# Prefetch schedule for per-batch transposed inputs on the Activation DMA queue, in a pipelined two-layer cross-attention kernel

A Trainium2 kernel in raw Bass, reviewed for correctness before it was run.

## The reference

~~~python
import numpy as np
import jax
import jax.numpy as jnp
def _softmax(x, axis=-1):
    return jax.nn.softmax(x, axis=axis)
def _gelu(x):
    return jax.nn.gelu(x, approximate=True)
def _silu(x):
    return jax.nn.silu(x)
def _sigmoid(x):
    return jax.nn.sigmoid(x)
def _layernorm(x, axis=-1, eps=1e-05):
    m = jnp.mean(x, axis=axis, keepdims=True)
    v = jnp.var(x, axis=axis, keepdims=True)
    return (x - m) / jnp.sqrt(v + eps)
def _scatter_add(tgt, idx, src, axis=0):
    return tgt.at[idx].add(src)
def _segment_sum(src, seg, n):
    return jax.ops.segment_sum(src, seg, n)
kernel_name = 'mk_xattn_seq_d2_seqx_r8_737aa5'
def setup_inputs(seed: int=0):
    np.random.seed(seed)
    _w = jnp.asarray
    def _rec_inputs():
        import jax
        import jax.numpy as jnp
        _rk = jax.random.key(seed)
        x = 7.22e-05 + 1 * jax.random.normal(jax.random.fold_in(_rk, 1), (16, 128, 256), jnp.float32)
        _lenS = 128 - jax.random.randint(jax.random.fold_in(_rk, 7), (16,), 0, max(1, 128 // 4) + 1, jnp.int32)
        _lenS2 = 128 - jax.random.randint(jax.random.fold_in(_rk, 8), (16,), 0, max(1, 128 // 4) + 1, jnp.int32)
        _ctx_2048P = jax.random.normal(jax.random.fold_in(_rk, 11), (16, 16, 256), jnp.float32)
        _ctx_2048c = jax.random.dirichlet(jax.random.fold_in(_rk, 511), 0.3 * jnp.ones((16,), jnp.float32), (16, 128))
        _ctx_2048t = jnp.einsum('bsk,bkd->bsd', _ctx_2048c, _ctx_2048P)
        _ctx_2048t = _ctx_2048t * jax.lax.rsqrt(jnp.mean(jnp.square(_ctx_2048t)) + 1e-12) * 0.953939
        ctx_2048 = 4.13588e-05 + 0.999923 * (_ctx_2048t + 0.3 * jax.random.normal(jax.random.fold_in(_rk, 611), (16, 128, 256), jnp.float32))
        _validS = jnp.arange(128)[None, :] < _lenS[:, None]
        _validS2 = jnp.arange(128)[None, :] < _lenS2[:, None]
        _causal = jnp.tril(jnp.ones((128, 128), dtype=bool))
        mask_Bx1xSxS2_ff0 = jnp.where(jnp.ones((16, 1, 128, 128), dtype=bool), 0.0, -1000000000.0).astype(jnp.float32)
        return (x, ctx_2048, mask_Bx1xSxS2_ff0)
    x, ctx_2048, mask_Bx1xSxS2_ff0 = _rec_inputs()
    def _L0_xattn_setup():
        import jax, jax.numpy as jnp
        import numpy as np
        H = 256
        NH = 32
        KVH = 8
        HD = H // NH
        GROUPS = NH // KVH
        EPS = 1e-06
        B, L, S = (4, 128, 128)
        def _gqa_forward(hidden_state, encoder_hidden_state, encoder_attention_mask, Wq, bq, Wk, bk, Wv, bv, Wo, bo, gamma, beta):
            b, l, _ = hidden_state.shape
            s = encoder_hidden_state.shape[1]
            q = hidden_state @ Wq + bq
            k = encoder_hidden_state @ Wk + bk
            v = encoder_hidden_state @ Wv + bv
            q = q.reshape(b, l, KVH, GROUPS, HD).transpose(0, 2, 3, 1, 4)
            k = k.reshape(b, s, KVH, HD).transpose(0, 2, 1, 3)
            v = v.reshape(b, s, KVH, HD).transpose(0, 2, 1, 3)
            scale = 1.0 / jnp.sqrt(jnp.asarray(HD, q.dtype))
            scores = jnp.einsum('bkgld,bksd->bkgls', q, k) * scale
            scores = scores + encoder_attention_mask[:, :, None, :, :]
            attn = jax.nn.softmax(scores, axis=-1)
            out = jnp.einsum('bkgls,bksd->bkgld', attn, v)
            out = out.transpose(0, 3, 1, 2, 4).reshape(b, l, H)
            out = out @ Wo + bo
            x = out + hidden_state
            mu = jnp.mean(x, axis=-1, keepdims=True)
            var = jnp.var(x, axis=-1, keepdims=True)
            return (x - mu) * jax.lax.rsqrt(var + EPS) * gamma + beta
        key = jax.random.key(seed)
        ks = jax.random.split(key, 12)
        sd = 0.02
        return {'hidden_state': jax.random.normal(ks[0], (B, L, H), jnp.float32), 'encoder_hidden_state': jax.random.normal(ks[1], (B, S, H), jnp.float32), 'encoder_attention_mask': jnp.zeros((B, 1, L, S), jnp.float32), 'Wq': jax.random.normal(ks[2], (H, H), jnp.float32) * sd, 'bq': jnp.zeros((H,), jnp.float32), 'Wk': jax.random.normal(ks[3], (H, KVH * HD), jnp.float32) * sd, 'bk': jnp.zeros((KVH * HD,), jnp.float32), 'Wv': jax.random.normal(ks[4], (H, KVH * HD), jnp.float32) * sd, 'bv': jnp.zeros((KVH * HD,), jnp.float32), 'Wo': jax.random.normal(ks[5], (H, H), jnp.float32) * sd, 'bo': jnp.zeros((H,), jnp.float32), 'gamma': jnp.ones((H,), jnp.float32), 'beta': jnp.zeros((H,), jnp.float32)}
    _L0_xattn_all = _L0_xattn_setup()
    _L0_xattn_in = {k: v for k, v in _L0_xattn_all.items() if k in ('Wq', 'bq', 'Wk', 'bk', 'Wv', 'bv', 'Wo', 'bo', 'gamma', 'beta')}
    del _L0_xattn_all
    def _L1_xattn_setup():
        import jax, jax.numpy as jnp
        import numpy as np
        H = 256
        NH = 32
        KVH = 8
        HD = H // NH
        GROUPS = NH // KVH
        EPS = 1e-06
        B, L, S = (4, 128, 128)
        def _gqa_forward(hidden_state, encoder_hidden_state, encoder_attention_mask, Wq, bq, Wk, bk, Wv, bv, Wo, bo, gamma, beta):
            b, l, _ = hidden_state.shape
            s = encoder_hidden_state.shape[1]
            q = hidden_state @ Wq + bq
            k = encoder_hidden_state @ Wk + bk
            v = encoder_hidden_state @ Wv + bv
            q = q.reshape(b, l, KVH, GROUPS, HD).transpose(0, 2, 3, 1, 4)
            k = k.reshape(b, s, KVH, HD).transpose(0, 2, 1, 3)
            v = v.reshape(b, s, KVH, HD).transpose(0, 2, 1, 3)
            scale = 1.0 / jnp.sqrt(jnp.asarray(HD, q.dtype))
            scores = jnp.einsum('bkgld,bksd->bkgls', q, k) * scale
            scores = scores + encoder_attention_mask[:, :, None, :, :]
            attn = jax.nn.softmax(scores, axis=-1)
            out = jnp.einsum('bkgls,bksd->bkgld', attn, v)
            out = out.transpose(0, 3, 1, 2, 4).reshape(b, l, H)
            out = out @ Wo + bo
            x = out + hidden_state
            mu = jnp.mean(x, axis=-1, keepdims=True)
            var = jnp.var(x, axis=-1, keepdims=True)
            return (x - mu) * jax.lax.rsqrt(var + EPS) * gamma + beta
        key = jax.random.key(seed)
        ks = jax.random.split(key, 12)
        sd = 0.02
        return {'hidden_state': jax.random.normal(ks[0], (B, L, H), jnp.float32), 'encoder_hidden_state': jax.random.normal(ks[1], (B, S, H), jnp.float32), 'encoder_attention_mask': jnp.zeros((B, 1, L, S), jnp.float32), 'Wq': jax.random.normal(ks[2], (H, H), jnp.float32) * sd, 'bq': jnp.zeros((H,), jnp.float32), 'Wk': jax.random.normal(ks[3], (H, KVH * HD), jnp.float32) * sd, 'bk': jnp.zeros((KVH * HD,), jnp.float32), 'Wv': jax.random.normal(ks[4], (H, KVH * HD), jnp.float32) * sd, 'bv': jnp.zeros((KVH * HD,), jnp.float32), 'Wo': jax.random.normal(ks[5], (H, H), jnp.float32) * sd, 'bo': jnp.zeros((H,), jnp.float32), 'gamma': jnp.ones((H,), jnp.float32), 'beta': jnp.zeros((H,), jnp.float32)}
    _L1_xattn_all = _L1_xattn_setup()
    _L1_xattn_in = {k: v for k, v in _L1_xattn_all.items() if k in ('Wq', 'bq', 'Wk', 'bk', 'Wv', 'bv', 'Wo', 'bo', 'gamma', 'beta')}
    del _L1_xattn_all
    return {'x': x, 'ctx_2048': ctx_2048, 'mask_Bx1xSxS2_ff0': mask_Bx1xSxS2_ff0, 'L0_xattn_Wq': _L0_xattn_in['Wq'], 'L0_xattn_bq': _L0_xattn_in['bq'], 'L0_xattn_Wk': _L0_xattn_in['Wk'], 'L0_xattn_bk': _L0_xattn_in['bk'], 'L0_xattn_Wv': _L0_xattn_in['Wv'], 'L0_xattn_bv': _L0_xattn_in['bv'], 'L0_xattn_Wo': _L0_xattn_in['Wo'], 'L0_xattn_bo': _L0_xattn_in['bo'], 'L0_xattn_gamma': _L0_xattn_in['gamma'], 'L0_xattn_beta': _L0_xattn_in['beta'], 'L1_xattn_Wq': _L1_xattn_in['Wq'], 'L1_xattn_bq': _L1_xattn_in['bq'], 'L1_xattn_Wk': _L1_xattn_in['Wk'], 'L1_xattn_bk': _L1_xattn_in['bk'], 'L1_xattn_Wv': _L1_xattn_in['Wv'], 'L1_xattn_bv': _L1_xattn_in['bv'], 'L1_xattn_Wo': _L1_xattn_in['Wo'], 'L1_xattn_bo': _L1_xattn_in['bo'], 'L1_xattn_gamma': _L1_xattn_in['gamma'], 'L1_xattn_beta': _L1_xattn_in['beta']}
def reference(x, ctx_2048, mask_Bx1xSxS2_ff0, L0_xattn_Wq, L0_xattn_bq, L0_xattn_Wk, L0_xattn_bk, L0_xattn_Wv, L0_xattn_bv, L0_xattn_Wo, L0_xattn_bo, L0_xattn_gamma, L0_xattn_beta, L1_xattn_Wq, L1_xattn_bq, L1_xattn_Wk, L1_xattn_bk, L1_xattn_Wv, L1_xattn_bv, L1_xattn_Wo, L1_xattn_bo, L1_xattn_gamma, L1_xattn_beta):
    import jax
    import jax.numpy as jnp
    def _L0_xattn_ref(hidden_state, encoder_hidden_state, encoder_attention_mask, Wq, bq, Wk, bk, Wv, bv, Wo, bo, gamma, beta):
        import jax, jax.numpy as jnp
        import numpy as np
        H = 256
        NH = 32
        KVH = 8
        HD = H // NH
        GROUPS = NH // KVH
        EPS = 1e-06
        B, L, S = (4, 128, 128)
        def _gqa_forward(hidden_state, encoder_hidden_state, encoder_attention_mask, Wq, bq, Wk, bk, Wv, bv, Wo, bo, gamma, beta):
            b, l, _ = hidden_state.shape
            s = encoder_hidden_state.shape[1]
            q = hidden_state @ Wq + bq
            k = encoder_hidden_state @ Wk + bk
            v = encoder_hidden_state @ Wv + bv
            q = q.reshape(b, l, KVH, GROUPS, HD).transpose(0, 2, 3, 1, 4)
            k = k.reshape(b, s, KVH, HD).transpose(0, 2, 1, 3)
            v = v.reshape(b, s, KVH, HD).transpose(0, 2, 1, 3)
            scale = 1.0 / jnp.sqrt(jnp.asarray(HD, q.dtype))
            scores = jnp.einsum('bkgld,bksd->bkgls', q, k) * scale
            scores = scores + encoder_attention_mask[:, :, None, :, :]
            attn = jax.nn.softmax(scores, axis=-1)
            out = jnp.einsum('bkgls,bksd->bkgld', attn, v)
            out = out.transpose(0, 3, 1, 2, 4).reshape(b, l, H)
            out = out @ Wo + bo
            x = out + hidden_state
            mu = jnp.mean(x, axis=-1, keepdims=True)
            var = jnp.var(x, axis=-1, keepdims=True)
            return (x - mu) * jax.lax.rsqrt(var + EPS) * gamma + beta
        return _gqa_forward(hidden_state, encoder_hidden_state, encoder_attention_mask, Wq, bq, Wk, bk, Wv, bv, Wo, bo, gamma, beta)
    def _L1_xattn_ref(hidden_state, encoder_hidden_state, encoder_attention_mask, Wq, bq, Wk, bk, Wv, bv, Wo, bo, gamma, beta):
        import jax, jax.numpy as jnp
        import numpy as np
        H = 256
        NH = 32
        KVH = 8
        HD = H // NH
        GROUPS = NH // KVH
        EPS = 1e-06
        B, L, S = (4, 128, 128)
        def _gqa_forward(hidden_state, encoder_hidden_state, encoder_attention_mask, Wq, bq, Wk, bk, Wv, bv, Wo, bo, gamma, beta):
            b, l, _ = hidden_state.shape
            s = encoder_hidden_state.shape[1]
            q = hidden_state @ Wq + bq
            k = encoder_hidden_state @ Wk + bk
            v = encoder_hidden_state @ Wv + bv
            q = q.reshape(b, l, KVH, GROUPS, HD).transpose(0, 2, 3, 1, 4)
            k = k.reshape(b, s, KVH, HD).transpose(0, 2, 1, 3)
            v = v.reshape(b, s, KVH, HD).transpose(0, 2, 1, 3)
            scale = 1.0 / jnp.sqrt(jnp.asarray(HD, q.dtype))
            scores = jnp.einsum('bkgld,bksd->bkgls', q, k) * scale
            scores = scores + encoder_attention_mask[:, :, None, :, :]
            attn = jax.nn.softmax(scores, axis=-1)
            out = jnp.einsum('bkgls,bksd->bkgld', attn, v)
            out = out.transpose(0, 3, 1, 2, 4).reshape(b, l, H)
            out = out @ Wo + bo
            x = out + hidden_state
            mu = jnp.mean(x, axis=-1, keepdims=True)
            var = jnp.var(x, axis=-1, keepdims=True)
            return (x - mu) * jax.lax.rsqrt(var + EPS) * gamma + beta
        return _gqa_forward(hidden_state, encoder_hidden_state, encoder_attention_mask, Wq, bq, Wk, bk, Wv, bv, Wo, bo, gamma, beta)
    x = _L0_xattn_ref(x, ctx_2048, mask_Bx1xSxS2_ff0, L0_xattn_Wq, L0_xattn_bq, L0_xattn_Wk, L0_xattn_bk, L0_xattn_Wv, L0_xattn_bv, L0_xattn_Wo, L0_xattn_bo, L0_xattn_gamma, L0_xattn_beta)
    x = _L1_xattn_ref(x, ctx_2048, mask_Bx1xSxS2_ff0, L1_xattn_Wq, L1_xattn_bq, L1_xattn_Wk, L1_xattn_bk, L1_xattn_Wv, L1_xattn_bv, L1_xattn_Wo, L1_xattn_bo, L1_xattn_gamma, L1_xattn_beta)
    return x
_drawn_inputs = setup_inputs
def setup_inputs(seed=0):
    import zlib
    import numpy as np
    out = dict(_drawn_inputs(seed))
    spreads = {'L0_xattn_bq': (0.0, 0.8),
     'L0_xattn_bk': (0.0, 0.8),
     'L0_xattn_bv': (0.0, 0.1),
     'L0_xattn_bo': (0.0, 0.1),
     'L0_xattn_gamma': (1.0, 0.2),
     'L0_xattn_beta': (0.0, 0.1),
     'L1_xattn_bq': (0.0, 0.8),
     'L1_xattn_bk': (0.0, 0.8),
     'L1_xattn_bv': (0.0, 0.1),
     'L1_xattn_bo': (0.0, 0.1),
     'L1_xattn_gamma': (1.0, 0.2),
     'L1_xattn_beta': (0.0, 0.1)}
    factors = {'L0_xattn_Wq': 8.0, 'L0_xattn_Wk': 8.0, 'L1_xattn_Wq': 8.0, 'L1_xattn_Wk': 8.0}
    for name, (base, spread) in spreads.items():
        noise = np.random.default_rng([zlib.crc32(name.encode()), seed]).standard_normal(out[name].shape)
        drawn = base * np.exp(spread * noise) if base else spread * noise
        out[name] = jnp.asarray(drawn.astype(out[name].dtype))
    for name, factor in factors.items():
        out[name] = (out[name] * factor).astype(out[name].dtype)
    return out
~~~

## The kernel before

This version deadlocked:

~~~text
DeadlockException: Deadlock detected!
simulate(): machine quiescent with 64 timeline(s) still parked — deadlock:
  core 0 I-1097: parked on SemWait { wait: SyncWait { sync_type: semaphore, id: 160, ant_name: Some("qkv_projected"), wait_mode: sem_ge_imm, wait_value: Some(5), wait_reg: None }, receive_overhead_ns: 4 }
  core 0 I-2289: parked on SemWait { wait: SyncWait { sync_type: semaphore, id: 167, ant_name: Some("scores_ready"), wait_mode: sem_ge_imm, wait_value: Some(4), wait_reg: None }, receive_overhead_ns: 7 }
  core 0 I-2291: parked on DeviceAcquire { device: Engine { engine: DVE, component: WAIT_STAGE }, role: OTHER, parts: DeviceParts { mask: 65535, mode: 0 } }
  core 0 I-2293: parked on DeviceAcquire { device: Engine { engine: DVE, component: WAIT_STAGE }, role: OTHER, parts: DeviceParts { mask: 65535, mode: 0 } }
  core 0 I-2295: parked on DeviceAcquire { device: Engine { engine: DVE, component: WAIT_STAGE }, role: OTHER, parts: DeviceParts { mask: 65535, mode: 0 } }
  core 0 I-2296: parked on DeviceAcquire { device: Engine { engine: DVE, component: WAIT_STAGE }, role: OTHER, parts: DeviceParts { mask: 65535, mode: 0 } }
  core 0 I-2298: parked on DeviceAcquire { device: Engine { engine: DVE, component: WAIT_STAGE }, role: OTHER, parts: DeviceParts { mask: 65535, mode: 0 } }
  core 0 I-2300: parked on DeviceAcquire { device: Engine { engine: DVE, component: WAIT_STAGE }, role: OTHER, parts: DeviceParts { mask: 65535, mode: 0 } }
[cut]
~~~

~~~python
from contextlib import ExitStack
import concourse.bass as bass
import numpy as np
from concourse import mybir
F32 = mybir.dt.float32
BF16 = mybir.dt.bfloat16
I32 = mybir.dt.int32
ALU = mybir.AluOpType
ACT = mybir.ActivationFunctionType
AX = mybir.AxisListType
P = 128
LAYERS, BATCH, L, S, D = 2, 16, 128, 128, 256
HEADS, KV, HD = 32, 8, 8
GROUP = HEADS // KV
KT = D // P
UNITS = LAYERS * BATCH
PARTS = 3
TERM_ROWS = PARTS * PARTS * HD
STACK_ROWS = TERM_ROWS + PARTS
RING = 4
HALF = KV // 2
KVD = KV * HD
SCALE = float(HD) ** -0.5
EPS = 1e-6
TWO_ONES = float(np.array([0x3F803F80], np.uint32).view(np.float32)[0])
LAG = 15
AHEAD = 4
V_AHEAD = 1
V_BEHIND = AHEAD - V_AHEAD
X_GROUP = 2
S_BANKS = 3
MAXT_STEPS, FLIP_STEPS, NORM_STEPS, LN_STEPS = 3, 4, 4, 4
STACK_DMAS = 2
EARLY = 3
LEAD = KT * D
VW = 4 * HD
def live(u):
    return 0 <= u < UNITS
def place(u):
    return u // BATCH, u % BATCH
def reads_before(u):
    return 6 * min(u, BATCH) + 4 * max(u - BATCH, 0)
def need(engine, sem, count):
    if count > 0:
        engine.wait_ge(sem, count)
def cross_attention(nc, x, inputs, mask, lead, w_q1, w_kv, w_o, rows, out):
    with ExitStack() as ctx:
        def sb(name, shape, dt):
            return ctx.enter_context(nc.sbuf_tensor(name, shape, dt))
        def sem(name):
            return ctx.enter_context(nc.semaphore(name))
        def sems(name, count):
            return [sem(f"{name}{n}") for n in range(count)]
        q_scratch = nc.dram_tensor("q_scratch", (UNITS, PARTS, P, KT * L), BF16).ap()
        k_scratch = nc.dram_tensor("k_scratch", (BATCH, LAYERS, HD, PARTS, KV * S), BF16).ap()
        x_sb = sb("x_sb", [P, BATCH, D], F32)
        in_sb = sb("in_sb", [P, BATCH, 2, KT, L], F32)
        mask_sb = sb("mask_sb", [P, BATCH, S], F32)
        lead_sb = sb("lead_sb", [P, LEAD + LAYERS * KT + 1], F32)
        wq1_sb = sb("wq1_sb", [P, LEAD], F32)
        wkv_sb = sb("wkv_sb", [P, KT, 2, LAYERS * KVD], F32)
        wo_sb = sb("wo_sb", [P, LAYERS, KT, D], F32)
        bq_scaled = sb("bq_scaled", [P, LAYERS * KT], F32)
        bv_sb = sb("bv_sb", [P, LAYERS, KVD], F32)
        rows_sb = sb("rows_sb", [P, LAYERS, 3 * D], F32)
        identf = sb("identf", [P, P], F32)
        awake = sb("awake", [P, 4 * P], BF16)
        qT = sb("qT", [P, 2, KT * L], F32)
        kT = sb("kT", [P, 2, S], F32)
        q_rest = sb("q_rest", [P, 2, KT * L], F32)
        k_rest = sb("k_rest", [P, 2, S], F32)
        q_parts = sb("q_parts", [P, 2, PARTS, KT * L], BF16)
        k_parts = sb("k_parts", [P, 2, PARTS, S], BF16)
        q_stack = sb("q_stack", [P, RING, HEADS, L], BF16)
        k_stack = sb("k_stack", [P, RING, KV, S], BF16)
        row_max = sb("row_max", [P, 2, HEADS], F32)
        max_parts = sb("max_parts", [PARTS * HEADS, 2, L], BF16)
        v_ones = sb("v_ones", [P, RING, KV * VW + 2 * HD], F32)
        v_later = sb("v_later", [P, BATCH, KV * VW + 2 * HD], F32)
        probs = sb("probs", [P, 2, KV, GROUP * L], F32)
        o_sb = sb("o_sb", [P, 16 * VW], F32)
        recip = sb("recip", [P, HEADS], F32)
        attn = sb("attn", [P, D], F32)
        attnT = sb("attnT", [P, KT, L], F32)
        x_bo = sb("x_bo", [P, D], F32)
        z = sb("z", [P, D], F32)
        stats = sb("stats", [P, 6], F32)
        mean_var = sb("mean_var", [P, 2], F32)
        var_eps = sb("var_eps", [P, 1], F32)
        minus_half = sb("minus_half", [P, 1], F32)
        rstd = sb("rstd", [P, 1], F32)
        normed = sb("normed", [P, D], F32)
        scaled = sb("scaled", [P, D], F32)
        y = sb("y", [P, 2, D], F32)
        mask_sum = sb("mask_sum", [P, HEADS], F32)
        mask_any = sb("mask_any", [1, 1], F32)
        mask_flag = sb("mask_flag", [1, 1], I32)
        def bank(name):
            return ctx.enter_context(nc.psum_tensor(name, [P, 512], F32))
        s_bank = [bank(f"s_bank{n}") for n in range(S_BANKS)]
        t_bank = [bank("t_bank0"), bank("t_bank1")]
        oT_bank = bank("oT_bank")
        qkv_bank = bank("qkv_bank")
        misc_bank = bank("misc_bank")
        maxT_ps = misc_bank[0:HEADS, 0:L]
        rest_ps = misc_bank[0:HEADS, L:2 * L]
        proj_ps = misc_bank[:, 0:D]
        def project_bank(u):
            return {1: t_bank[0], 2: t_bank[1], 3: oT_bank}.get(u, qkv_bank)
        lead_loaded = sem("lead_loaded")
        wq1_loaded = sem("wq1_loaded")
        wkv_loaded = sem("wkv_loaded")
        bv_loaded = sem("bv_loaded")
        rows_loaded = sems("rows_loaded", LAYERS)
        wo_loaded = sems("wo_loaded", LAYERS)
        masks_loaded = sem("masks_loaded")
        x_loaded = sems("x_loaded", BATCH // X_GROUP)
        inputs_loaded = sems("inputs_loaded", BATCH)
        stacks_loaded = sems("stacks_loaded", RING)
        first_loaded = sems("first_loaded", EARLY)
        q_stored = sems("q_stored", 2)
        k_stored = sems("k_stored", 2)
        max_rows_loaded = sems("max_rows_loaded", 2)
        y_left = sems("y_left", 2)
        awake_set = sem("awake_set")
        ident_step = sem("ident_step")
        consts_set = sem("consts_set")
        k_padded = sem("k_padded")
        v_padded = sem("v_padded")
        v_later_padded = sem("v_later_padded")
        sum_cleared = sem("sum_cleared")
        bias_scaled = sem("bias_scaled")
        sum_found = sem("sum_found")
        sumT_ready = sem("sumT_ready")
        any_found = sem("any_found")
        flag_ready = sem("flag_ready")
        qkv_projected = sem("qkv_projected")
        qk_read = sem("qk_read")
        q_split = sems("q_split", 2)
        k_split = sems("k_split", 2)
        v_ready = sem("v_ready")
        scores_ready = sem("scores_ready")
        max_done = sem("max_done")
        maxT_ready = sem("maxT_ready")
        max_high = sem("max_high")
        maxT_step = sem("maxT_step")
        scoresT_ready = sem("scoresT_ready")
        exp_done = sem("exp_done")
        oT_ready = sem("oT_ready")
        flip_step = sem("flip_step")
        proj_ready = sem("proj_ready")
        x_bo_ready = sem("x_bo_ready")
        norm_step = sem("norm_step")
        ln_step = sem("ln_step")
        yT_ready = sem("yT_ready")
        yT_copied = sem("yT_copied")
        def split(engine, f, rest, parts, step, done):
            engine.tensor_tensor(rest, f, parts[0], ALU.subtract).then_inc(step, 1)
            engine.tensor_tensor(parts[1], f, parts[0], ALU.subtract).then_inc(step, 1)
            engine.wait_ge(step, done + 2)
            engine.tensor_tensor(parts[2], rest, parts[1], ALU.subtract).then_inc(step, 1)
        def split_qk(engine, u):
            two = u % 2
            need(engine, qk_read, reads_before(u) + 4)
            split(engine, qT[:, two], q_rest[:, two], [q_parts[:, two, n] for n in range(PARTS)],
                  q_split[two], PARTS * (u // 2))
            if u < BATCH:
                need(engine, qk_read, reads_before(u + 1))
                split(engine, kT[:, two], k_rest[:, two], [k_parts[:, two, n] for n in range(PARTS)],
                      k_split[two], PARTS * (u // 2))
        def blocks_of(v):
            return v[:, :, 0:KV * VW].rearrange("p r (h c) -> p r h c", c=VW)
        block = ctx.enter_context(nc.Block())
        rows_d = rows.rearrange("(a n) -> a n", a=LAYERS)
        def load_inputs(engine, b):
            engine.dma_start(in_sb[:, b].rearrange("p a k l -> p (a k l)"),
                             inputs[:, b].rearrange("p a k l -> p (a k l)")).then_inc(inputs_loaded[b], 16)
        def load_stacks(engine, u):
            layer, b = place(u)
            slot, two = u % RING, u % 2
            loaded = first_loaded[u] if u < EARLY else stacks_loaded[slot]
            need(engine, scoresT_ready, KV * (u - RING + 1))
            if u < RING:
                engine.wait_ge(k_padded, 1)
            engine.wait_ge(q_stored[two], 16 * (u // 2 + 1))
            engine.dma_start(q_stack[0:TERM_ROWS, slot].rearrange("p h l -> p (h l)"),
                             q_scratch[u].rearrange("a (d h) n -> (a d) (h n)", d=HD).unsqueeze(1)
                             .broadcast_to([PARTS * HD, PARTS, HEADS * L])).then_inc(loaded, 16)
            if layer == 0:
                engine.wait_ge(k_stored[two], 16 * PARTS * (u // 2 + 1))
            engine.dma_start(k_stack[0:TERM_ROWS, slot].rearrange("p h l -> p (h l)"),
                             k_scratch[b, layer].rearrange("d a n -> (d a) n").partition_broadcast(PARTS)
                             ).then_inc(loaded, 16)
        @block.sync
        def _(sp):
            sp.dma_start(lead_sb[:], lead).then_inc(lead_loaded, 16)
            sp.dma_start(wkv_sb[:].rearrange("p k a n -> p (k a n)"), w_kv).then_inc(wkv_loaded, 16)
            sp.dma_start(mask_sb[:].rearrange("p b s -> p (b s)"), mask).then_inc(masks_loaded, 16)
            load_inputs(sp, 2)
            load_inputs(sp, 3)
            def store_parts(u):
                two = u % 2
                sp.wait_ge(q_split[two], PARTS * (u // 2 + 1))
                sp.dma_start(q_scratch[u].rearrange("a p n -> p a n"), q_parts[:, two]).then_inc(q_stored[two], 16)
                if u < BATCH:
                    sp.wait_ge(k_split[two], PARTS * (u // 2 + 1))
                    for part in range(PARTS):
                        sp.dma_start(k_scratch[u, :, :, part].rearrange("a d (h s) -> (a d) h s", h=KV),
                                     k_parts[:, two, part]).then_inc(k_stored[two], 16)
            def load_max_rows(u):
                slot, two = u % RING, u % 2
                need(sp, scoresT_ready, KV * (u - RING + 1))
                sp.wait_ge(maxT_step, MAXT_STEPS * (u + 1))
                sp.dma_start(q_stack[TERM_ROWS:STACK_ROWS, slot], max_parts[:, two]).then_inc(max_rows_loaded[two], 16)
            def store_y(u):
                sp.wait_ge(ln_step, LN_STEPS * (u + 1))
                sp.dma_start(out[u - BATCH], y[:, u % 2]).then_inc(y_left[u % 2], 16)
            for t in range(-AHEAD, UNITS + 5):
                if live(t - 1):
                    load_max_rows(t - 1)
                if BATCH <= t - 4 < UNITS:
                    store_y(t - 4)
                u = t + AHEAD if t + AHEAD < EARLY else t + AHEAD - 1
                if t + AHEAD != EARLY and live(u):
                    store_parts(u)
                if EARLY <= t + 2 < UNITS:
                    load_stacks(sp, t + 2)
            for two in range(2):
                sp.wait_ge(y_left[two], 16 * BATCH // 2)
                sp.wait_ge(q_stored[two], 16 * UNITS // 2)
                sp.wait_ge(k_stored[two], 16 * PARTS * BATCH // 2)
        @block.gpsimd
        def _(pool):
            nc.gpsimd.memset(awake[:], 0.0).then_inc(awake_set, 1)
            nc.gpsimd.memset(identf[:], 0.0).then_inc(ident_step, 1)
            pool.wait_ge(ident_step, 1)
            nc.gpsimd.affine_select(out=identf[:], in_=identf[:], compare_op=ALU.not_equal, fill=1.0, base=0,
                                    pattern=[[-1, P]], channel_multiplier=1).then_inc(ident_step, 1)
            nc.gpsimd.memset(mask_sum[:], 0.0).then_inc(sum_cleared, 1)
            nc.gpsimd.memset(minus_half[:], -0.5).then_inc(consts_set, 1)
            nc.gpsimd.memset(v_later[:], 0.0).then_inc(v_later_padded, 1)
            pool.wait_ge(v_later_padded, 1)
            nc.gpsimd.memset(blocks_of(v_later)[:, :, :, 3 * HD:4 * HD], 1.0).then_inc(v_later_padded, 1)
            def layer_norm(u):
                layer, b = place(u)
                if u == 0:
                    pool.wait_ge(consts_set, 1)
                done = LN_STEPS * u
                pool.wait_ge(norm_step, NORM_STEPS * (u + 1))
                nc.gpsimd.tensor_tensor(rstd[:], var_eps[:], minus_half[:], ALU.pow).then_inc(ln_step, 1)
                pool.wait_ge(ln_step, done + 1)
                nc.gpsimd.tensor_scalar(normed[:], z[:], mean_var[:, 0:1], rstd[:, 0:1],
                                        ALU.subtract, ALU.mult).then_inc(ln_step, 1)
                pool.wait_ge(ln_step, done + 2)
                nc.gpsimd.tensor_tensor(scaled[:], normed[:], rows_sb[:, layer, D:2 * D], ALU.mult).then_inc(ln_step, 1)
                if layer == 1:
                    need(pool, y_left[u % 2], 16 * ((u - BATCH) // 2))
                pool.wait_ge(ln_step, done + 3)
                nc.gpsimd.tensor_tensor(x_sb[:, b] if layer == 0 else y[:, u % 2], scaled[:],
                                        rows_sb[:, layer, 2 * D:3 * D], ALU.add).then_inc(ln_step, 1)
            def add_bo(u):
                layer, b = place(u)
                if b == 0:
                    pool.wait_ge(rows_loaded[layer], 16)
                if layer == 0 and b % X_GROUP == 0:
                    pool.wait_ge(x_loaded[b // X_GROUP], 16)
                if layer == 1:
                    pool.wait_ge(ln_step, LN_STEPS * (b + 1))
                need(pool, norm_step, NORM_STEPS * (u - 1) + 1)
                nc.gpsimd.tensor_tensor(x_bo[:], x_sb[:, b], rows_sb[:, layer, 0:D], ALU.add).then_inc(x_bo_ready, 1)
            for t in range(-AHEAD, UNITS + 5):
                if live(t - 4):
                    layer_norm(t - 4)
                if live(t - 3):
                    add_bo(t - 3)
                if 2 <= t + AHEAD < UNITS:
                    split_qk(pool, t + AHEAD)
        @block.scalar
        def _(act):
            load_inputs(act, 0)
            load_inputs(act, 1)
            act.dma_start(bv_sb[:], rows_d[:, 3 * D:3 * D + KVD].partition_broadcast(P)).then_inc(bv_loaded, 16)
            def exp(g):
                if not live(g // KV):
                    return
                u, kv = g // KV, g % KV
                act.wait_ge(scoresT_ready, g + 1)
                need(act, oT_ready, 2 * (u - 2) + kv // HALF + 1)
                nc.scalar.activation(probs[:, u % 2, kv], t_bank[kv % 2][:], ACT.Exp).then_inc(exp_done, 1)
            def read_q(u, k):
                layer, two = u // BATCH, u % 2
                if k == 0:
                    act.wait_ge(qkv_projected, u + 1)
                    need(act, q_split[two], PARTS * (u // 2))
                    need(act, q_stored[two], 16 * (u // 2))
                for q in (qT[:, two, k * L:(k + 1) * L], q_parts[:, two, 0, k * L:(k + 1) * L]):
                    nc.scalar.activation(q, project_bank(u)[:, k * L:(k + 1) * L], ACT.Identity,
                                         bias=bq_scaled[:, layer * KT + k:layer * KT + k + 1],
                                         scale=SCALE).then_inc(qk_read, 1)
            def read_k(u):
                two = u % 2
                need(act, k_split[two], PARTS * (u // 2))
                need(act, k_stored[two], 16 * PARTS * (u // 2))
                for k in (kT[:, two], k_parts[:, two, 0]):
                    nc.scalar.activation(k, project_bank(u)[:, D:D + S], ACT.Identity,
                                         bias=lead_sb[:, LEAD + LAYERS * KT:]).then_inc(qk_read, 1)
            def max_first(u):
                act.wait_ge(maxT_ready, u + 1)
                need(act, max_rows_loaded[u % 2], 16 * (u // 2))
                nc.scalar.activation(max_parts[0:HEADS, u % 2], maxT_ps, ACT.Copy).then_inc(max_high, 1)
            def copy_yT(b):
                act.wait_ge(yT_ready, b + 1)
                nc.scalar.activation(in_sb[:, b, 0].rearrange("p k l -> p (k l)"), qkv_bank[:, 0:KT * L],
                                     ACT.Copy).then_inc(yT_copied, 1)
            def sum_mask():
                act.wait_ge(masks_loaded, 16)
                act.wait_ge(sum_cleared, 1)
                nc.scalar.activation(probs[:, 0, 0:KV // 2].rearrange("p h n -> p (h n)"),
                                     mask_sb[:].rearrange("p b s -> p (b s)"), ACT.Abs,
                                     accum_out=mask_sum[:, 0:1]).then_inc(sum_found, 1)
            def load_later(t):
                if AHEAD <= t + AHEAD < BATCH:
                    load_inputs(act, t + AHEAD) if t > 0 else None
                if t in (1, 8):
                    layer = t // 8
                    act.dma_start(rows_sb[:, layer],
                                  rows_d[layer:layer + 1, 0:3 * D].partition_broadcast(P)).then_inc(rows_loaded[layer], 16)
                if 0 < t < BATCH and t % X_GROUP == 1:
                    act.dma_start(x_sb[:, t - 1:t - 1 + X_GROUP],
                                  x[t - 1:t - 1 + X_GROUP].rearrange("b l d -> l b d")).then_inc(x_loaded[t // X_GROUP], 16)
                if t in (2, 10):
                    layer = t // 10
                    act.dma_start(wo_sb[:, layer].rearrange("p k n -> p (k n)"),
                                  w_o[:, layer * LEAD:(layer + 1) * LEAD]).then_inc(wo_loaded[layer], 16)
                if t == 9:
                    act.dma_start(wq1_sb[:], w_q1).then_inc(wq1_loaded, 16)
            act.wait_ge(lead_loaded, 16)
            nc.scalar.activation(bq_scaled[:], lead_sb[:, LEAD:LEAD + LAYERS * KT], ACT.Copy,
                                 scale=SCALE).then_inc(bias_scaled, 1)
            act.wait_ge(bias_scaled, 1)
            for t in range(-AHEAD, UNITS + 5):
                g = KV * t - LAG
                exp(g)
                exp(g + 1)
                if live(t - 1):
                    max_first(t - 1)
                exp(g + 2)
                if live(t + AHEAD):
                    read_q(t + AHEAD, 0)
                exp(g + 3)
                if live(t + AHEAD):
                    read_q(t + AHEAD, 1)
                exp(g + 4)
                if t + AHEAD < BATCH:
                    read_k(t + AHEAD)
                if t == -AHEAD:
                    sum_mask()
                    act.wait_ge(sum_found, 1)
                exp(g + 5)
                exp(g + 6)
                exp(g + 7)
                if 0 <= t - 4 < BATCH:
                    copy_yT(t - 4)
                u = t + AHEAD - 1
                if 0 <= u < EARLY - 1:
                    load_stacks(act, u)
                if t == 0:
                    load_stacks(act, EARLY - 1)
                load_later(t)
        @block.vector
        def _(dve):
            nc.vector.memset(k_stack[64:96].rearrange("p r h l -> p (r h l)").bitcast(F32), TWO_ONES).then_inc(k_padded, 1)
            nc.vector.memset(v_ones[:], 0.0).then_inc(v_padded, 1)
            dve.wait_ge(v_padded, 1)
            nc.vector.memset(blocks_of(v_ones)[:, :, :, 3 * HD:4 * HD], 1.0).then_inc(v_padded, 1)
            def flag():
                dve.wait_ge(sumT_ready, 1)
                nc.vector.tensor_reduce(mask_any[:], misc_bank[0:1, 0:P], AX.X, ALU.max).then_inc(any_found, 1)
                dve.wait_ge(any_found, 1)
                nc.vector.tensor_scalar(mask_flag[:], mask_any[:], 0.0, None, ALU.not_equal).then_inc(flag_ready, 1)
            def maximum(u, kv):
                if not live(u):
                    return
                dve.wait_ge(scores_ready, KV * u + kv + 1)
                if kv == 0:
                    need(dve, maxT_ready, u - 1)
                nc.vector.tensor_reduce(row_max[:, u % 2, GROUP * kv:GROUP * (kv + 1)],
                                        s_bank[(KV * u + kv) % S_BANKS][:].rearrange("p (g s) -> p g s", g=GROUP),
                                        AX.X, ALU.max, negate=True).then_inc(max_done, 1)
            def max_rows(u):
                high, mid, low = (max_parts[HEADS * n:HEADS * (n + 1), u % 2] for n in range(PARTS))
                dve.wait_ge(max_high, u + 1)
                nc.vector.tensor_tensor(mid, maxT_ps, high, ALU.subtract).then_inc(maxT_step, 1)
                nc.vector.tensor_tensor(rest_ps, maxT_ps, high, ALU.subtract).then_inc(maxT_step, 1)
                dve.wait_ge(maxT_step, MAXT_STEPS * u + 2)
                nc.vector.tensor_tensor(low, rest_ps, mid, ALU.subtract).then_inc(maxT_step, 1)
            def blocks(v):
                return v.rearrange("p (b n c) -> p b n c", b=4, n=4)
            def flip_o(u):
                dve.wait_ge(oT_ready, 2 * (u + 1))
                nc.vector.transpose(blocks(o_sb[:]), oT_bank[:].rearrange("p (n b l) -> p b n l", n=4, b=4)
                                    ).then_inc(flip_step, 1)
            def reciprocal(u):
                dve.wait_ge(flip_step, FLIP_STEPS * u + 1)
                o = o_sb[:].rearrange("p (n c) -> p n c", c=2 * HD)
                nc.vector.reciprocal(recip[:], o[:, :, HD]).then_inc(flip_step, 1)
            def normalise(u):
                dve.wait_ge(flip_step, FLIP_STEPS * u + 2)
                o = o_sb[:].rearrange("p (n c) -> p n c", c=2 * HD)
                nc.vector.tensor_tensor(attn[:].rearrange("p (n d) -> p n d", d=HD), o[:, :, 0:HD],
                                        recip[:].unsqueeze(2).broadcast_to([P, HEADS, HD]), ALU.mult).then_inc(flip_step, 1)
            def flip_attn(u):
                dve.wait_ge(flip_step, FLIP_STEPS * u + 3)
                need(dve, proj_ready, u)
                nc.vector.transpose(attnT[:].rearrange("p k (b l) -> p b k l", b=4),
                                    attn[:].rearrange("p (b k c) -> p b k c", b=4, k=KT)).then_inc(flip_step, 1)
            def residual(u):
                dve.wait_ge(proj_ready, u + 1)
                dve.wait_ge(x_bo_ready, u + 1)
                need(dve, ln_step, LN_STEPS * (u - 1) + 2)
                nc.vector.tensor_tensor(z[:], proj_ps, x_bo[:], ALU.add).then_inc(norm_step, 1)
                dve.wait_ge(norm_step, NORM_STEPS * u + 1)
                nc.vector.bn_stats(stats[:], z[:]).then_inc(norm_step, 1)
            def variance(u):
                dve.wait_ge(norm_step, NORM_STEPS * u + 2)
                nc.vector.bn_aggr(mean_var[:], stats[:]).then_inc(norm_step, 1)
                dve.wait_ge(norm_step, NORM_STEPS * u + 3)
                nc.vector.tensor_scalar(var_eps[:], mean_var[:, 1:2], EPS, None, ALU.add).then_inc(norm_step, 1)
            def values(b):
                v_ps = project_bank(b + V_BEHIND)[:, D + S:D + 2 * S]
                def heads(v):
                    return v.rearrange("p (h d) -> p h d", d=HD)
                if b == 0:
                    dve.wait_ge(bv_loaded, 16)
                    dve.wait_ge(v_padded, 2)
                    dve.wait_ge(v_later_padded, 2)
                dve.wait_ge(qk_read, reads_before(b + V_BEHIND + 1))
                need(dve, oT_ready, 2 * (b - RING + 1))
                for layer, to in ((0, v_ones[:, b % RING]), (1, v_later[:, b])):
                    nc.vector.tensor_tensor(to[:, 2 * HD:].rearrange("p (h c) -> p h c", c=VW)[:, :, 0:HD],
                                            heads(v_ps[:, layer * KVD:(layer + 1) * KVD]), heads(bv_sb[:, layer]),
                                            ALU.add).then_inc(v_ready, 1)
            for t in range(-AHEAD, UNITS + 5):
                if t == -AHEAD:
                    split_qk(dve, 0)
                    flag()
                if t == -AHEAD + 1:
                    split_qk(dve, 1)
                maximum(t, 0)
                if live(t - 4):
                    variance(t - 4)
                maximum(t, 1)
                if live(t - 3):
                    flip_o(t - 3)
                maximum(t, 2)
                if live(t - 3):
                    reciprocal(t - 3)
                if live(t - 1):
                    max_rows(t - 1)
                maximum(t, 3)
                if live(t - 3):
                    normalise(t - 3)
                maximum(t, 4)
                if live(t - 3):
                    flip_attn(t - 3)
                maximum(t, 5)
                if 0 <= t + V_AHEAD < BATCH:
                    values(t + V_AHEAD)
                maximum(t, 6)
                maximum(t, 7)
                if live(t - 3):
                    residual(t - 3)
        @block.tensor
        def _(pe):
            def scores(u, kv, masked):
                if not live(u):
                    return
                layer, b = place(u)
                slot, n = u % RING, KV * u + kv
                to = s_bank[n % S_BANKS]
                if kv == 0:
                    if u < EARLY:
                        pe.wait_ge(first_loaded[u], 16 * STACK_DMAS)
                    else:
                        pe.wait_ge(stacks_loaded[slot], 16 * STACK_DMAS * (u // RING + (slot >= EARLY)))
                need(pe, max_done, n - S_BANKS + 1)
                for g in range(GROUP):
                    mm = nc.tensor.matmul(to[:, g * S:(g + 1) * S],
                                          q_stack[0:TERM_ROWS, slot, GROUP * kv + g], k_stack[0:TERM_ROWS, slot, kv],
                                          start=(g == 0), stop=(g == GROUP - 1 and not masked), skip_group_check=True)
                if masked:
                    mm = nc.tensor.matmul(to[:].rearrange("p (g s) -> p g s", g=GROUP), identf[:],
                                          mask_sb[:, b:b + 1].broadcast_to([P, GROUP, S]),
                                          start=False, stop=True, skip_group_check=True)
                mm.then_inc(scores_ready, 1)
            def scoresT(g, masked):
                if not live(g // KV):
                    return
                u, kv = g // KV, g % KV
                slot, two = u % RING, u % 2
                if g == 0:
                    pe.wait_ge(qk_read, reads_before(AHEAD - 1))
                if kv == 0:
                    pe.wait_ge(max_rows_loaded[two], 16 * (u // 2 + 1))
                need(pe, exp_done, g - 1)
                mm = nc.tensor.matmul(t_bank[kv % 2][:], k_stack[0:STACK_ROWS, slot, kv],
                                      q_stack[0:STACK_ROWS, slot, GROUP * kv:GROUP * (kv + 1)],
                                      start=True, stop=not masked)
                if masked:
                    mm = nc.tensor.matmul(t_bank[kv % 2][:].rearrange("p (g l) -> p g l", g=GROUP),
                                          mask_sb[:, u % BATCH], identf[:].unsqueeze(1).broadcast_to([P, GROUP, L]),
                                          start=False, stop=True)
                mm.then_inc(scoresT_ready, 1)
            def project(u):
                layer, b = place(u)
                to = project_bank(u)
                if u == 0:
                    pe.wait_ge(lead_loaded, 16)
                if u == BATCH:
                    pe.wait_ge(wq1_loaded, 16)
                if u >= AHEAD:
                    pe.wait_ge(qk_read, reads_before(u))
                    need(pe, v_ready, 2 * min(u - V_BEHIND, BATCH))
                need(pe, yT_copied, min(u - AHEAD - 4, BATCH))
                if layer == 0:
                    pe.wait_ge(inputs_loaded[b], 16)
                w = (lead_sb if layer == 0 else wq1_sb)[:, 0:LEAD].rearrange("p (k n) -> p k n", k=KT)
                for n in range(KT):
                    for k in range(KT):
                        mm = nc.tensor.matmul(to[:, n * L:(n + 1) * L], w[:, k, n * P:(n + 1) * P], in_sb[:, b, 0, k],
                                              start=(n == 0 and k == 0), stop=(k == KT - 1), skip_group_check=True)
                if u == 0:
                    pe.wait_ge(wkv_loaded, 16)
                if layer == 0:
                    for k in range(KT):
                        mm = nc.tensor.matmul(to[:, D:D + S], wkv_sb[:, k, 0], in_sb[:, b, 1, k],
                                              start=False, stop=(k == KT - 1), skip_group_check=True)
                if 0 <= u - V_BEHIND < BATCH:
                    for k in range(KT):
                        mm = nc.tensor.matmul(to[:, D + S:D + 2 * S], in_sb[:, u - V_BEHIND, 1, k], wkv_sb[:, k, 1],
                                              start=False, stop=(k == KT - 1), skip_group_check=True)
                mm.then_inc(qkv_projected, 1)
            def transpose_max(u):
                pe.wait_ge(max_done, KV * (u + 1))
                if live(u - 3):
                    pe.wait_ge(norm_step, NORM_STEPS * (u - 3) + 1)
                else:
                    need(pe, maxT_step, MAXT_STEPS * u)
                nc.tensor.transpose(maxT_ps, row_max[:, u % 2], identf[:]).then_inc(maxT_ready, 1)
            def probs_v(u, half):
                layer, b = place(u)
                pe.wait_ge(exp_done, KV * u + HALF * (half + 1))
                if u == 0:
                    pe.wait_ge(qk_read, reads_before(AHEAD))
                if half == 0:
                    need(pe, flip_step, FLIP_STEPS * (u - 1) + 1)
                    pe.wait_ge(v_ready, 2 * min(u + 1, BATCH))
                for odd in range(2):
                    for j in range(HALF):
                        kv = half * HALF + j
                        first = kv * VW + 2 * HD * (1 - odd)
                        v = v_ones[:, b % RING, first:first + VW] if layer == 0 else v_later[:, b, first:first + VW]
                        mm = nc.tensor.matmul(
                            oT_bank[32 * j:32 * (j + 1), half * 2 * L:(half + 1) * 2 * L].rearrange("p (a l) -> p a l", a=2), v,
                            probs[:, u % 2, kv].rearrange("p (a c l) -> p c a l", a=2, c=2)[:, odd],
                            start=(odd == 0), stop=(odd == 1), skip_group_check=True)
                mm.then_inc(oT_ready, 1)
            def project_out(u, t):
                layer = u // BATCH
                pe.wait_ge(flip_step, FLIP_STEPS * (u + 1))
                if u % BATCH == 0:
                    pe.wait_ge(wo_loaded[layer], 16)
                if live(t - 1):
                    pe.wait_ge(maxT_step, MAXT_STEPS * t)
                else:
                    need(pe, norm_step, NORM_STEPS * (u - 1) + 1)
                for k in range(KT):
                    mm = nc.tensor.matmul(proj_ps, attnT[:, k], wo_sb[:, layer, k], start=(k == 0), stop=(k == KT - 1))
                mm.then_inc(proj_ready, 1)
            def transpose_y(b, t):
                pe.wait_ge(ln_step, LN_STEPS * (b + 1))
                need(pe, qk_read, reads_before(min(t + AHEAD + 1, UNITS)))
                need(pe, v_ready, 2 * min(t + V_AHEAD + 1, BATCH))
                for k in range(KT):
                    mm = nc.tensor.transpose(qkv_bank[:, k * L:(k + 1) * L], x_sb[:, b, k * P:(k + 1) * P], identf[:])
                mm.then_inc(yT_ready, 1)
            def phase(t, masked):
                g = KV * t - LAG
                scores(t, 0, masked)
                scoresT(g, masked)
                if live(t - 3):
                    probs_v(t - 3, 1)
                scores(t, 1, masked)
                scoresT(g + 1, masked)
                if live(t - 1):
                    transpose_max(t - 1)
                scores(t, 2, masked)
                scoresT(g + 2, masked)
                if live(t + AHEAD):
                    project(t + AHEAD)
                scores(t, 3, masked)
                scoresT(g + 3, masked)
                scores(t, 4, masked)
                scoresT(g + 4, masked)
                if live(t - 2):
                    probs_v(t - 2, 0)
                scores(t, 5, masked)
                scoresT(g + 5, masked)
                scores(t, 6, masked)
                scoresT(g + 6, masked)
                if live(t - 3):
                    project_out(t - 3, t)
                scores(t, 7, masked)
                scoresT(g + 7, masked)
                if 0 <= t - 4 < BATCH:
                    transpose_y(t - 4, t)
            pe.wait_ge(awake_set, 1)
            for n in range(9):
                nc.tensor.matmul(s_bank[n % 2][:], awake[:, 0:P], awake[:], start=True, stop=True)
            project(0)
            project(1)
            pe.wait_ge(ident_step, 2)
            pe.wait_ge(sum_found, 1)
            nc.tensor.transpose(misc_bank[0:HEADS, 0:P], mask_sum[:], identf[:]).then_inc(sumT_ready, 1)
            project(2)
            project(3)
            pe.wait_ge(flag_ready, 1)
            any_mask = pe.value_load(mask_flag[0:1, 0:1])
            with pe.If(any_mask):
                for t in range(UNITS + 4):
                    phase(t, True)
            with pe.Else():
                for t in range(UNITS + 4):
                    phase(t, False)
def kernel(**inputs):
    import concourse.bacc as bacc
    from concourse.bass_utils import run_bass_kernel_spmd
    def both(name):
        return [np.asarray(inputs[f"L{n}_xattn_{name}"]) for n in range(LAYERS)]
    def by_partition(w):
        return w.reshape(KT, P, -1).transpose(1, 0, 2).reshape(P, -1)
    q_order = np.arange(D).reshape(HEADS // 2, 2, HD).transpose(1, 2, 0).reshape(-1)
    k_order = np.arange(KVD).reshape(KV, HD).T.reshape(-1)
    x, context = np.asarray(inputs["x"]), np.asarray(inputs["ctx_2048"])
    w_q = [by_partition(w[:, q_order]) for w in both("Wq")]
    b_q = [b[q_order].reshape(KT, P).T for b in both("bq")]
    b_k = np.concatenate([b[k_order] for b in both("bk")])[:, None]
    transposed = np.stack([x, context]).transpose(3, 1, 0, 2).reshape(KT, P, BATCH, 2, L)
    arrays = {
        "x": x,
        "inputs": transposed.transpose(1, 2, 3, 0, 4),
        "mask": np.asarray(inputs["mask_Bx1xSxS2_ff0"])[:, 0].transpose(1, 0, 2).reshape(L, BATCH * S),
        "lead": np.concatenate([w_q[0], *b_q, b_k], axis=1),
        "w_q1": w_q[1],
        "w_kv": by_partition(np.concatenate([w[:, k_order] for w in both("Wk")] + both("Wv"), axis=1)),
        "w_o": np.concatenate([by_partition(w) for w in both("Wo")], axis=1),
        "rows": np.stack([np.concatenate(r) for r in zip(both("bo"), both("gamma"), both("beta"), both("bv"))]),
    }
    arrays["rows"] = arrays["rows"].reshape(-1)
    nc = bacc.Bacc("TRN2", target_bir_lowering=False, num_devices=1)
    arrays = {name: np.ascontiguousarray(a) for name, a in arrays.items()}
    args = [nc.dram_tensor(name, a.shape, mybir.dt.from_np(a.dtype), kind="ExternalInput").ap()
            for name, a in arrays.items()]
    result = nc.dram_tensor("result", (BATCH, L, D), F32, kind="ExternalOutput").ap()
    cross_attention(nc, *args, result)
    done = run_bass_kernel_spmd(nc, [arrays], core_ids=[0])
    return done.results[0]["result"]
~~~

## The change

The kernel runs two grouped-query cross-attention layers over 16 batches as 32 pipelined units, with every engine following a shared trip counter and hand-placed semaphores. The edit changes which trip of the Activation engine starts the load of each batch's transposed `x` and context. Batches 0 to 3 are loaded up front by two queues, and each later batch is now started two trips before the projection that uses it. This lets the projections run ahead of the attention work with their operands already in SBUF.

~~~diff
--- before.py
+++ after.py
@@ -318,10 +318,10 @@
                 nc.scalar.activation(probs[:, 0, 0:KV // 2].rearrange("p h n -> p (h n)"),
                                      mask_sb[:].rearrange("p b s -> p (b s)"), ACT.Abs,
                                      accum_out=mask_sum[:, 0:1]).then_inc(sum_found, 1)
             def load_later(t):
-                if AHEAD <= t + AHEAD < BATCH:
-                    load_inputs(act, t + AHEAD) if t > 0 else None
+                if AHEAD <= t + AHEAD + 2 < BATCH:
+                    load_inputs(act, t + AHEAD + 2)
                 if t in (1, 8):
                     layer = t // 8
                     act.dma_start(rows_sb[:, layer],
                                   rows_d[layer:layer + 1, 0:3 * D].partition_broadcast(P)).then_inc(rows_loaded[layer], 16)
~~~

## The check

The check is the build for the chip, then a run in the instruction-level simulator with its race detector on. The run must end, and the outputs must be finite and agree with the reference within bounds. The ways it can end:

A. it passes
B. a data race: two accesses to the same memory (SBUF, PSUM or DRAM) that nothing orders, a PSUM bank conflict among them
C. a semaphore race: a wait that different increments can meet, or an increment or clear that is not ordered with a wait and can change what the wait sees
D. deadlock or hang: instructions wait on each other for ever, whether the build finds the cycle, the simulator stops, or the run times out
E. NaN or inf turns up in an output or on the way
F. wrong values: finite, but they differ from the reference by more than the check allows
G. a read of memory that was never written or still holds another tile's data, or an access out of bounds
H. the build refuses the kernel: no space, an operand or instruction that the hardware rules do not allow, or a check of the builder such as low-precision accumulation
I. the chip stops the program with an error

## The review, before the run

**Input loads (the changed code).** `project(b)` waits `inputs_loaded[b]` at 16 for every layer-0 unit. ACT loads 0 and 1 and SP loads 2 and 3 up front. The old guard with `if t > 0` issued `t + 4` for t = 1..11, which is batches 5 to 15. Batch 4 was never loaded. That agrees with the report: ACT waits for `qkv_projected` 5, and DVE waits for `scores_ready` 4 behind a PE stuck in `project(4)`.

The new guard `AHEAD <= t + AHEAD + 2 < BATCH` holds for t = -2..9 and issues `t + 6`, which is 4 to 15. Each batch is loaded once, on its own semaphore. Batch b is issued at trip b-6 and used by PE in phase b-4. `in_sb[:, b]` has no earlier reader. Its later writer `copy_yT(b)` runs at trip b+4, behind `yT_ready`, which PE raises after `project(b)`.

**Can ACT reach trip -2's load?** It first passes `load_stacks(act, 0)` and `load_stacks(act, 1)`. These need `q_stored` and `k_stored` of units 0 and 1, split by DVE at its first two trips and stored by SP. None depends on `project(4)`. `load_stacks(act, 2)` at t = 0 needs unit 2, split by Pool at t = -2. Safe.

**Steady-state cycles.**
- ACT `read_q(t+4)` needs the store of unit t+2, in SP trip t-1. That sits behind `load_max_rows(t-2)` and `store_y(t-5)`, both fed by trip t-1.
- `load_stacks(t+2)` needs `scoresT_ready` ≥ 8(t-1). Unit t-2's kv 1..7 finish in phase t.
- `transpose_max(t-1)` needs `residual(t-4)`, at the end of DVE trip t-1.
- `project_out(t-3)` needs `flip_attn(t-3)`, after `maximum(t, 4)`; PE issues `scores(t, 4)` earlier in the phase.
- `transpose_y(t-4)` needs `values(t+1)`, which waits for ACT reads of the same trip and for `oT_ready` 2(t-2), which PE raises in `probs_v(t-3, 1)` earlier in the phase.

No cycle found.

**PSUM banks.**
- `qkv_bank`: `project(u)` waits all reads of u-1, `v_ready` ≥ 2(u-3) and `yT_copied` ≥ u-8. These cover ACT, DVE and the transposed y.
- `t_bank`: units 1 and 2 are drained by `reads_before(AHEAD - 1)` = 18 before g = 0; later reuse waits `exp_done` ≥ g-1.
- `oT_bank`: unit 3's q, k and v are drained by `qk_read` ≥ 24 and `v_ready` ≥ 2. Reuse waits `FLIP_STEPS * (u - 1) + 1`.
- `misc_bank`: `transpose_max` waits `residual`'s read, `max_rows` waits `max_high`, and `project_out` waits `maxT_step` ≥ 3t. At t = 33 and 34 it waits `norm_step` instead.
- `s_bank`: `max_done` ≥ n-2 is right for three banks.

One `start` per shared bank is sound. The Trainium skill's PSUM page says the first matmul clears written-bits over the bank, so the other columns overwrite first. In `probs_v`, half 1's start clears only bits of the finished half 0, whose data stays.

**Ring buffers and counts.** `probs` waits `oT_ready` 2(u-2)+kv//4+1. `v_ones` waits 2(b-3). `stacks_loaded` thresholds give 32 for u = 3 and u = 4, and 64 for u = 7. `qk_read` gains 6 per layer-0 unit and 4 per layer-1 unit, matching `reads_before`. Final SP waits of 128, 256 and 384 equal the totals. `q_split` passes from DVE to Pool, ordered through ACT's wait and `qk_read`.

**Layout.** q rows are a·24+d·3+c and k rows c'·24+d·3+a', so 72 rows give all nine part products. Rows 72 to 74 pair ones with the three parts of the negated maximum. The two 32×32 flips give channel half·128+32j+8g+d, matching `wo_sb`.

**Uninitialised reads.** `v_ones`, `v_later`, `k_stack[64:96]` and `mask_sum` are filled behind awaited semaphores.

**Numerics.** Three bf16 parts keep roughly fp32 scores, and the maximum is subtracted before `Exp`. No overflow is expected.

**Least trust.** The later stages never ran in the deadlocked version. The weakest is `q_stack[TERM_ROWS:STACK_ROWS, slot], max_parts[:, two]`, which folds 96 source partitions into 3. Element order agrees (part·32+head), but its addressing rests on the builder.

Chances: A 0.86, B 0.04, C 0.01, D 0.03, E 0.01, F 0.03, G 0.01, H 0.01, I 0.00.

Forecast: A

## The result

The version passed the check. It also gave the right result on a Trainium2 chip.

## Why

**What decides it.** The earlier version stopped with ACT parked on `qkv_projected` at 5 and DVE on `scores_ready` at 4. The only change is in `load_later`, and the new version passed in the simulator and on the chip.

**Where the old version stuck.** The value 5 is `act.wait_ge(qkv_projected, u + 1)` with u = 4, in ACT trip 0. The value 4 is unit 0, kv 3. In PE phase 0, `project(4)` comes just before `scores(0, 3)`, so both waits point to a PE that never finished `project(4)`. PE's own line is not in the printed part of the report.

`project(4)` waits on `inputs_loaded[4]`. The up-front loads cover batches 0 to 3. The old guard with `if t > 0` issued `t + AHEAD` for t = 1 to 11, which is batches 5 to 15. Nothing ever raised `inputs_loaded[4]`.

**A second fault sat behind it.** In ACT's trip t, `read_q(t + AHEAD, 0)` comes before `load_later(t)`. `read_q` waits for `project(t + 4)`, which waits for input t + 4. The old code issued that same input at the end of that same trip. The waiter therefore stands ahead of the load it depends on.

Allowing t = 0 in the old line would have supplied batch 4 on paper and still hung in trip 0. That variant was not run.

**Why the new schedule holds.** The guard is true for t = -2 to 9 and issues `t + 6`, so batches 4 to 15 are each loaded once. Batch b is issued at trip b-6, and ACT first waits for its projection at trip b-4. One trip ahead would already break the cycle by code order (not run).

ACT reaches the end of trip -2 without batch 4. `read_q(2, 0)` needs `project(2)`, whose input SP loads. `load_stacks(act, 1)` needs unit 1, which DVE splits in its second trip and SP stores.

**`in_sb` reuse.** `copy_yT(b)` overwrites `in_sb[:, b, 0]` at trip b+4. It waits `yT_ready`, which PE raises long after `project(b)` read the input. Layer 1 reads the copy behind `yT_copied`.

**`qkv_bank`.** `transpose_y(t-4)` overwrites the q columns of `project(t+4)`. It waits `reads_before(min(t + AHEAD + 1, UNITS))` for ACT and `v_ready` at 2·min(t+2, 16) for DVE. `project(t+5)` then waits `yT_copied` at t-3, which includes batch t-4. Together these cover each reader of the bank. Some of them overlap: `values(t+1)` itself waits for the ACT reads before it raises `v_ready`, so a lower count on one wait need not expose the bank.

**`misc_bank`.** From t = 4 on, `transpose_max(t-1)` waits `NORM_STEPS * (u - 3) + 1`, which is the residual's read of unit t-4. Up to t = 32, `project_out(t-3)` waits `MAXT_STEPS * t`, the end of `max_rows(t-1)`; at t = 33 and 34 it waits `norm_step` instead.

**`q_parts` reuse.** `split_qk` does not wait on `q_stored` itself. It waits on `qk_read`, and ACT's `read_q` waited on `q_stored[two]` before raising it.

**Not settled.** The check's mask is all zeros, so `pe.If(any_mask)` took the `Else` branch. The masked branch was not run with these inputs. No run removes one of the waits above, so whether each of them is needed is not shown.

## On a chip

The version also gave the right result on a Trainium2 chip, with these inputs, which speaks for that run and not for every timing. The check's race detector counts a PSUM bank conflict among its data races, and the version passed it. The Trainium skill's "PSUM — Partial Sum Buffer" page describes such a collision as a hardware error with wrong data. The masked branch stays untried on both, which rests on the code: the reference builds an all-zero mask.

## The review in hindsight

The forecast was right. The step that decided it was "The new guard `AHEAD <= t + AHEAD + 2 < BATCH` holds for t = -2..9 and issues `t + 6`, which is 4 to 15", followed by the check that ACT can reach trip -2 without `project(4)`.

One part was thin. "Batch 4 was never loaded" is true, but it is only half of what was wrong. In the old ACT loop `read_q(t + AHEAD, 0)` stands before `load_later(t)`, so batches 5 to 15 were also issued behind the wait that needed them. The review gives "issued at trip b-6 and used by PE in phase b-4" without saying why a lead of zero trips would hang.

It also did not remark that the zero mask leaves the `phase(t, True)` branch untried. The doubt about `max_parts` spreading 96 partitions over 3 rows was fair to raise.

## What to carry to other kernels

When a load is moved between trips of a hand-synchronised loop, list which indices it issues over the whole range, then check its place inside the issuing engine's trip. A DMA issued from an engine sits behind every wait earlier in that engine's code, so it must come before the first wait in that code that depends on its data. After a deadlock, repairing the missing index alone may expose an ordering cycle behind it, so check both.
